# A change to a kernel

A Trainium2 kernel in raw Bass. Each change is traced through the code before it is run; then its result is given, and at the end why.

## The inputs

From the reference program:

~~~python
kernel_name = 'mk_gnn_ffn_d1_gnn_r8_ab80e1'
~~~

The reference program's inputs, by name, type and shape:

~~~text
x: float32 [12500, 256]
src: int32 [212500]
dst: int32 [212500]
edge_weight: float32 [212500]
L0_gnn_W: float32 [256, 256]
L0_gnn_b: float32 [256]
L0_ffn_Wr: float32 [256, 8]
L0_ffn_br: float32 [8]
L0_ffn_W1: float32 [8, 256, 256]
L0_ffn_b1: float32 [8, 256]
L0_ffn_g1: float32 [8, 256]
L0_ffn_be1: float32 [8, 256]
L0_ffn_m1: float32 [8, 256]
L0_ffn_v1: float32 [8, 256]
L0_ffn_W2: float32 [8, 256, 256]
L0_ffn_b2: float32 [8, 256]
L0_ffn_g2: float32 [8, 256]
L0_ffn_be2: float32 [8, 256]
L0_ffn_m2: float32 [8, 256]
L0_ffn_v2: float32 [8, 256]
L0_ffn_Wo: float32 [8, 256, 256]
L0_ffn_bo: float32 [8, 256]
~~~

## The kernel

This version passes the check below. Parts that the changes do not touch are left out, as marked.

~~~python
from contextlib import ExitStack
import concourse.bass as bass
from concourse import mybir
F32 = mybir.dt.float32
F32R = mybir.dt.float32r
I32 = mybir.dt.int32
ALU = mybir.AluOpType
ACT = mybir.ActivationFunctionType
AX_X = mybir.AxisListType.X
P = 128
D = 256
KT = D // P
E = 8
N = 12500
NE = 212500
NT = 125
TILES = N // NT
GT = 4
GN = GT * NT
G = TILES // GT
C = 18
WIN = C * P
PC = 3
PT = C // PC
PG = PT * GT
PS = PG // E
GR = 8
SR = 4
AHEAD = 2
LEAD = PG + PG // 2
ROWS = 125
COLS = NE // ROWS
XN = 5
XC = N // NT // XN
XB = 8
LN_EPS = 1e-5
BN_EPS = 1e-3
NPAR = 5
def gnn_experts(nc, x, src, dst, edge_weight, W, b, Wr, br, W1, b1, g1, be1, m1, v1,
                W2, b2, g2, be2, m2, v2, Wo, bo, out):
    xn_table = nc.dram_tensor("xn_table", [N, D], F32).ap()
    with ExitStack() as ctx:
        def sb(name, shape, dt=F32):
            return ctx.enter_context(nc.sbuf_tensor(name, shape, dt))
        def sem(name):
            return ctx.enter_context(nc.semaphore(name))
        with ExitStack() as early:
            xbuf = early.enter_context(nc.sbuf_tensor("xbuf", [P, XB, XN * D], F32))
            dstrows = early.enter_context(nc.sbuf_tensor("dstrows", [P, COLS], I32))
            below = early.enter_context(nc.sbuf_tensor("below", [P, COLS], F32))
            node_i = early.enter_context(nc.sbuf_tensor("node_i", [P, NT], I32))
            thr_i = early.enter_context(nc.sbuf_tensor("thr_i", [P, TILES], I32))
            thrp_i = early.enter_context(nc.sbuf_tensor("thrp_i", [P, 1], I32))
            row_hit = early.enter_context(nc.sbuf_tensor("row_hit", [P, TILES], F32))
            bn_row = [early.enter_context(nc.sbuf_tensor(f"bn_row{n}", [NPAR * E * KT, P], F32)) for n in (1, 2)]
            bn_col = [early.enter_context(nc.sbuf_tensor(f"bn_col{n}", [P, NPAR * E * KT], F32)) for n in (1, 2)]
        w_hi = [sb(f"w{n}_hi", [P, E, KT, D], F32R) for n in (1, 2, 3)]
        w_lo = [sb(f"w{n}_lo", [P, E, KT, D], F32R) for n in (1, 2, 3)]
        gw_hi = sb("gw_hi", [P, KT, D], F32R)
        gw_lo = sb("gw_lo", [P, KT, D], F32R)
        wr_sb = sb("wr_sb", [P, KT, E])
        wr_hi = sb("wr_hi", [P, KT, E], F32R)
        wr_lo = sb("wr_lo", [P, KT, E], F32R)
        bn_scale = [sb(f"bn_scale{n}", [P, E * KT]) for n in (1, 2)]
        bn_bias = [sb(f"bn_bias{n}", [P, E * KT]) for n in (1, 2)]
        b_row = sb("b_row", [1, D])
        br_row = sb("br_row", [1, E])
        bo_sb = sb("bo_sb", [E, D])
        ones = sb("ones", [P, P])
        ident = sb("ident", [P, P])
        node_f = sb("node_f", [P, NT])
        find = sb("find", [P, 8])
        first_i = sb("first_i", [P, 1], I32)
        row_i = sb("row_i", [P, 1], I32)
        starts = sb("starts", [1, TILES], I32)
        thr_f = sb("thr_f", [P, TILES])
# ... lines 77 to 87 left out
        x2_hi = sb("x2_hi", [P, KT, GN], F32R)
        x2_lo = sb("x2_lo", [P, KT, GN], F32R)
        agg_hi = sb("agg_hi", [P, KT, GN], F32R)
        agg_lo = sb("agg_lo", [P, KT, GN], F32R)
        x1 = sb("x1", [NT, GT, D])
        stat = sb("stat", [P, XN, 6])
        small = sb("small", [P, 2, 4, XN])
        eps = sb("eps", [P, 2])
        affine = sb("affine", [P, 2, XN * XC])
        probs = sb("probs", [NT, GT, E])
        psmall = sb("psmall", [NT, 2, GT])
        probs_t = sb("probs_t", [E, GT, NT])
        y = nat[0:NT, 0, :].rearrange("p (t d) -> p t d", t=GT)
        h_full = nat[:, 1, :].rearrange("p (k n) -> p k n", k=KT)[:, :, 0:GN]
        xn2 = nat[0:NT, 2, :].rearrange("p (t d) -> p t d", t=GT)
        agg = nat[0:NT, 3, :].rearrange("p (t d) -> p t d", t=GT)
        def ps(name):
            return ctx.enter_context(nc.psum_tensor(name, [P, 512], F32))
# ... lines 106 to 109 left out
        ps_mix = ps("ps_mix")
        s_small = sem("small_loaded")
# ... lines 112 to 126 left out
        s_starts = sem("starts_written")
        s_win = [sem(f"window_loaded{i}") for i in range(GT)]
        s_wraw = [sem(f"weights_loaded{i}") for i in range(2)]
        s_whi = sem("weights_hi_done")
        s_wlo = sem("weights_lo_done")
        s_bnt = sem("bn_transposed")
        s_bnvar = sem("bn_variances_there")
        s_bndev = sem("bn_deviations_done")
        s_bn = sem("bn_folded")
        s_setup = sem("dve_setup_step")
        s_step = sem("dve_step")
        s_gath = [sem(f"rows_gathered{i}") for i in range(GR)]
        s_go = sem("gather_may_start")
        s_hot = sem("onehot_built")
        s_piece = sem("piece_summed")
        s_aggn = sem("agg_copied")
        s_ta = sem("agg_transposed")
        s_tahi = sem("agg_hi_done")
        s_talo = sem("agg_lo_done")
        s_wp = sem("w_product_done")
        s_x1in = sem("x_tile_loaded")
# ... lines 148 to 151 left out
        s_x2hi = sem("x2_hi_done")
        s_x2lo = sem("x2_lo_done")
        s_lg = sem("logits_done")
        s_lgs = sem("logits_shifted")
        s_exp = sem("exp_done")
        s_prob = sem("probs_done")
        s_pt = sem("probs_transposed")
        s_pts = sem("probs_t_copied")
        s_bo = sem("bo_product_done")
        s_boy = sem("bo_added")
# ... lines 162 to 164 left out
        s_l2 = sem("layer2_done")
        s_h2 = sem("h2_hi_done")
        s_h2lo = sem("h2_lo_done")
        s_l3 = sem("layer3_done")
        s_y = sem("y_added")
        s_out = sem("y_stored")
        BODY_STEPS = 11
        FULL, NO_SECOND, LAST = (True, True, True), (True, False, True), (False, False, False)
        def group_loop(eng, body):
            with eng.Fori(0, G - 2) as g:
                body(g, FULL)
            body(G - 2, NO_SECOND)
            body(G - 1, LAST)
        def has_pieces(parts, s):
            return parts[0] if s < E // 2 else parts[1]
        block = ctx.enter_context(nc.Block())
        @block.sync
        def _(sp):
            sp.dma_start(first_i[0:ROWS, :], dst.rearrange("(r c) -> r c", c=COLS)[:, 0:1],
                         allow_slow_non_contiguous=True).then_inc(s_first, 16)
            x_v = x.rearrange("(p n) d -> p (n d)", p=NT)
            def load_x(c):
                if c >= XB:
                    sp.wait_ge(s_xout[c % XB], 16 * (c // XB))
                sp.dma_start(xbuf[0:NT, c % XB, :], x_v[:, c * XN * D:(c + 1) * XN * D]).then_inc(s_xin[c % XB], 16)
            for c in range(XB):
                load_x(c)
            for n, pars in enumerate(((b1, g1, be1, m1, v1), (b2, g2, be2, m2, v2))):
                for q, par in enumerate(pars):
                    sp.dma_start(bn_row[n][q * E * KT:(q + 1) * E * KT, :],
                                 par.rearrange("e (k p) -> (e k) p", p=P)).then_inc(s_small, 16)
            sp.dma_start(b_row[:], b.unsqueeze(0)).then_inc(s_small, 16)
            sp.dma_start(br_row[:], br.unsqueeze(0)).then_inc(s_small, 16)
            sp.dma_start(wr_sb[:], Wr.rearrange("(k p) e -> p k e", p=P)).then_inc(s_small, 16)
            sp.dma_start(bo_sb[:], bo).then_inc(s_small, 16)
            for c in range(XB, XC):
                load_x(c)
            sp.wait_ge(s_starts, 1)
            def load_window(tile, i):
                start = sp.value_load(starts[0:1, bass.ds(tile, 1)], min_val=0, max_val=NE - WIN)
                for to, of in ((idx, src), (win_dst, dst), (win_w, edge_weight)):
                    sp.dma_start(to[:, i, :], of[bass.ds(start, WIN)].rearrange("(p c) -> p c", c=C)
                                 ).then_inc(s_win[i], 16)
            for tile in range(GT):
                load_window(tile, tile)
            for n in range(13):
                if n >= 2:
                    sp.wait_ge(s_wlo, n - 1)
                if n == 0:
                    sp.dma_start(nat[:, 0, 0:KT * D].rearrange("p (k d) -> p k d", k=KT),
# ... lines 215 to 222 left out
            def load_x1(g):
                sp.dma_start(x1[:], x_t[bass.ds(g, 1)].rearrange("o p t d -> (o p) t d")).then_inc(s_x1in, 16)
            load_x1(0)
            for tile in range(GT, GT + 2 + AHEAD):
                sp.wait_ge(s_piece, PT * (tile - GT + 1))
                load_window(tile, tile % GT)
            def body(g, parts):
                for s in range(0, E, 2):
                    if parts == FULL:
                        tile = 2 + AHEAD + s // 2
                        sp.wait_ge(s_piece, PT * GT * g + PT * (tile + 1))
                        load_window(GT * g + GT + tile, tile % GT)
                    if parts[2] and s == 2:
                        sp.wait_ge(s_y, GT * E * g + GT)
                        load_x1(g + 1)
                sp.wait_ge(s_y, GT * E * g + GT * E)
                sp.dma_start(out_t[bass.ds(g, 1)].rearrange("o p t d -> (o p) t d"), y).then_inc(s_out, 16)
            group_loop(sp, body)
            sp.wait_ge(s_out, 16 * G)
        @block.gpsimd
        def _(pool):
# ... lines 244 to 258 left out
            for i in range(XB):
                pool.wait_ge(s_xout[i], 16 * len(range(i, XC, XB)))
            def gather(g, r, first=False):
                tile, u = r // PT, r % PT
                if u == 0:
                    pool.wait_ge(s_win[tile], 48 * g + 48)
                if not (first and r < GR):
                    pool.wait_ge(s_piece, PG * g + r - GR + 1)
                pool.sem_inc(s_go, 1)
                for c in range(PC):
                    pool.indirect_dma_start(out=gath[:, r % GR, c, :], out_offset=None, in_=xn_table,
                                            in_offset=bass.IndirectOffsetOnAxis(
                                                ap=idx[:, tile, u * PC + c:u * PC + c + 1], axis=0),
                                            ).then_inc(s_gath[r % GR], 16)
# ... lines 273 to 278 left out
        def _(act):
            xn_v = xn_table.rearrange("(p n) d -> p (n d)", p=NT)
            def deviations(n, half, wanted):
                act.wait_ge(s_var, wanted)
                nc.scalar.activation(small[0:NT, half, 3, 0:n], small[0:NT, half, 2, 0:n], ACT.Sqrt,
                                     bias=eps[0:NT, 0:1]).then_inc(s_dev, 1)
            deviations(XN, 0, 1)
            for c in range(XC):
# ... lines 287 to 289 left out
                for n in range(XN):
                    j = c * XN + n
                    last = nc.scalar.activation(xbuf[0:NT, c % XB, n * D:(n + 1) * D],
                                                xbuf[0:NT, c % XB, n * D:(n + 1) * D], ACT.Identity,
                                                bias=affine[0:NT, 1, j:j + 1], scale=affine[0:NT, 0, j:j + 1])
                last.then_inc(s_norm, 1)
                act.wait_ge(s_norm, c + 1)
                act.dma_start(xn_v[:, c * XN * D:(c + 1) * XN * D], xbuf[0:NT, c % XB, :]).then_inc(s_xout[c % XB], 16)
            for n in range(2):
                act.wait_ge(s_bnvar, n + 1)
                vv = bn_col[n][:, (NPAR - 1) * E * KT:]
                nc.scalar.activation(vv, vv, ACT.Sqrt, bias=eps[:, 1:2]).then_inc(s_bndev, 1)
            act.wait_ge(s_bn, 1)
            for i in range(XB):
                act.wait_ge(s_xout[i], 16 * len(range(i, XC, XB)))
            def weights_hi(n):
                act.wait_ge(s_wraw[n % 2], 16 * (n // 2 + 1))
                if n == 0:
                    nc.scalar.copy(gw_hi[:].rearrange("p k d -> p (k d)"), nat[:, 0, 0:KT * D]).then_inc(s_whi, 1)
                    return
                layer, pair = divmod(n - 1, 4)
                nc.scalar.copy(w_hi[layer][:, 2 * pair:2 * pair + 2].rearrange("p e k d -> p (e k d)"),
                               nat[:, n % 2, :]).then_inc(s_whi, 1)
            def copy_agg(tile, i):
                act.wait_ge(s_piece, PT * tile + PT)
                nc.scalar.copy(agg[:, i, :], ps_agg[0:NT, i % 2 * D:(i % 2 + 1) * D]).then_inc(s_aggn, 1)
            def split_hi(g, done, hi, out_sem, k):
                act.wait_ge(done, KT * g + k + 1)
                nc.scalar.copy(hi[:, k, :], ps_mix[:, 0:GN]).then_inc(out_sem, 1)
            def norm(g):
                act.wait_ge(s_ln2, g + 1)
                if not (isinstance(g, int) and g == 0):
                    act.wait_ge(s_t2, KT * g)
                for i in range(GT):
                    last = nc.scalar.activation(xn2[:, i, :], x1[:, i, :], ACT.Identity,
                                                bias=affine[0:NT, 1, i:i + 1], scale=affine[0:NT, 0, i:i + 1])
                last.then_inc(s_xn2, 1)
            for i in range(GT):
                for n in range(3 * i, 3 * i + 3):
# ... lines 329 to 337 left out
            for k in range(KT):
                split_hi(0, s_t2, x2_hi, s_x2hi, k)
            def hidden(g, s, layer, first):
                done, ps_in, hi, hi_done, lo_done, freed = (
                    (s_l1, ps_h1, h1_hi, s_h1, s_h1lo, s_l2), (s_l2, ps_h2, h2_hi, s_h2, s_h2lo, s_l3))[layer]
                for k in range(KT):
                    act.wait_ge(done, KT * (E * g + s) + k + 1)
                    if layer == 1:
                        act.wait_ge(s_h1lo, KT * (E * g + s) + k + 1)
                    elif not (first and s == 0):
                        act.wait_ge(s_h2lo, KT * (E * g + s - 1) + k + 1)
                    col = s * KT + k
                    nc.scalar.activation(h_full[:, k, :], ps_in[k][:, 0:GN], ACT.Relu,
                                         bias=bn_bias[layer][:, col:col + 1], scale=bn_scale[layer][:, col:col + 1])
                    if k == 0 and not (first and s == 0):
                        if layer == 0:
                            act.wait_ge(s_l2, KT * (E * g + s))
                        else:
                            act.wait_ge(s_l3, GT * (E * g + s))
                    nc.scalar.activation(hi[:, k, :], ps_in[k][:, 0:GN], ACT.Relu,
                                         bias=bn_bias[layer][:, col:col + 1],
                                         scale=bn_scale[layer][:, col:col + 1]).then_inc(hi_done, 1)
            def body(g, parts, first=False):
                def copy_done(s):
                    if has_pieces(parts, s) and s % 2 == 1:
                        i = (s // 2 + 2) % GT
                        if i == 0:
                            act.wait_ge(s_ta, KT * g + 2 * KT)
                        copy_agg(GT * g + GT + 2 + s // 2, i)
                for s in range(E):
                    hidden(g, s, 0, first)
                    if s < E - 1:
                        copy_done(s)
                    if s == 0:
                        act.wait_ge(s_lgs, g + 1)
                        nc.scalar.activation(probs[:], probs[:], ACT.Exp).then_inc(s_exp, 1)
                    if parts[2] and s == 4:
                        for k in range(KT):
                            split_hi(g + 1, s_ta, agg_hi, s_tahi, k)
                    if parts[2] and s == 5:
                        deviations(GT, 0, g + XC + 2)
                    if parts[2] and s == 6:
                        norm(g + 1)
                    if parts[2] and s == 7:
                        for k in range(KT):
                            split_hi(g + 1, s_t2, x2_hi, s_x2hi, k)
                    hidden(g, s, 1, first)
                copy_done(E - 1)
            body(0, FULL, first=True)
            with act.Fori(1, G - 2) as g:
                body(g, FULL)
            body(G - 2, NO_SECOND)
            body(G - 1, LAST)
        @block.vector
        def _(dve):
            steps = [0]
            def setup(ins):
                ins.then_inc(s_setup, 1)
                steps[0] += 1
                dve.wait_ge(s_setup, steps[0])
# ... lines 398 to 406 left out
            setup(v.tensor_scalar(find[0:TILES, 1:2], ps_mix[0:TILES, 0:1], -1.0, 0.0, ALU.add, ALU.max))
            v.tensor_copy(row_i[0:TILES, :], find[0:TILES, 1:2]).then_inc(s_row_i, 1)
            setup(v.tensor_copy(find[0:TILES, 2:3], thrp_i[0:TILES, :]))
            def layer_norm_stats(n, half, src_of, link):
                for m in range(n):
                    last = v.bn_stats(stat[0:NT, m, :], src_of(m))
                link(last)
                st = stat[0:NT, 0:n, :]
                sm = [small[0:NT, half, q, 0:n] for q in range(4)]
                v.tensor_tensor(sm[0], st[:, :, 1], st[:, :, 4], ALU.add)
                v.tensor_tensor(sm[1], st[:, :, 1], st[:, :, 4], ALU.subtract)
                link(v.tensor_tensor(sm[2], st[:, :, 2], st[:, :, 5], ALU.add))
                link(v.scalar_tensor_tensor(sm[3], sm[1], 0.25, sm[1], ALU.mult, ALU.mult))
                return v.scalar_tensor_tensor(sm[2], sm[2], 1.0 / D, sm[3], ALU.mult, ALU.add)
            def layer_norm_affine(n, half, j, link):
                sm = [small[0:NT, half, q, 0:n] for q in range(4)]
                link(v.reciprocal(affine[0:NT, 0, j:j + n], sm[3]))
                return v.scalar_tensor_tensor(affine[0:NT, 1, j:j + n], sm[0], -0.5, affine[0:NT, 0, j:j + n],
                                              ALU.mult, ALU.mult)
            for c in range(XC + 1):
                if c < XC:
                    dve.wait_ge(s_xin[c % XB], 16 * (c // XB + 1))
                    layer_norm_stats(XN, c % 2, lambda m: xbuf[0:NT, c % XB, m * D:(m + 1) * D],
                                     setup).then_inc(s_var, 1)
                if c > 0:
                    dve.wait_ge(s_dev, c)
                    layer_norm_affine(XN, (c - 1) % 2, (c - 1) * XN, setup).then_inc(s_stat, 1)
                if c == 4:
                    dve.wait_ge(s_dstrows, 16)
# ... lines 436 to 441 left out
                    dve.wait_ge(s_start_t, 1)
                    v.tensor_copy(starts[:], ps_mix[0:1, 0:TILES]).then_inc(s_starts, 1)
            dve.wait_ge(s_bnt, 1)
            for n in range(2):
                v.tensor_copy(bn_col[n][:], ps_mix[:, n * D:n * D + NPAR * E * KT]).then_inc(s_bnvar, 1)
                bb, gg, be, mm, vv = (bn_col[n][:, q * E * KT:(q + 1) * E * KT] for q in range(NPAR))
                dve.wait_ge(s_bndev, n + 1)
                setup(v.reciprocal(vv, vv))
                setup(v.tensor_tensor(bn_scale[n][:], gg, vv, ALU.mult))
                setup(v.tensor_tensor(bb, bb, mm, ALU.subtract))
                setup(v.tensor_tensor(bb, bb, bn_scale[n][:], ALU.mult))
                last = v.tensor_tensor(bn_bias[n][:], bb, be, ALU.add)
            last.then_inc(s_bn, 1)
            setup(v.tensor_copy(wr_hi[:], wr_sb[:]))
            setup(v.tensor_tensor(wr_lo[:], wr_sb[:], wr_hi[:].bitcast(F32), ALU.subtract))
            def stage(g, tile, i):
                dve.wait_ge(s_win[i], 48 * g + 48)
                return v.tensor_scalar(rel[:, i, :], win_dst[:, i, :], thr_f[:, bass.ds(tile, 1)], None, ALU.subtract)
            def onehot(q, r):
                i, u = r // PT % GT, r % PT
                dve.wait_ge(s_piece, q - SR + 1) if not (isinstance(q, int) and q < SR) else None
                for c in range(PC):
                    k = u * PC + c
                    last = v.tensor_scalar(hot[:, r % SR, c, :], node_f[:], rel[:, i, k:k + 1],
                                           win_w[:, i, k:k + 1], ALU.is_equal, ALU.mult)
                last.then_inc(s_hot, 1)
            def lo_half(lo, whole, hi, lo_done):
                v.tensor_tensor(lo, whole, hi.bitcast(F32), ALU.subtract).then_inc(lo_done, 1)
            def add_x1(g, i):
                dve.wait_ge(s_wp, 2 * g + i + 1)
                v.tensor_tensor(x1[:, 2 * i:2 * i + 2, :], ps_mix[0:NT, :].rearrange("p (t d) -> p t d", t=2),
                                x1[:, 2 * i:2 * i + 2, :], ALU.add).then_inc(s_x1, 1)
            weights_left = list(range(13))
            def split_weights():
                n = weights_left.pop(0)
                dve.wait_ge(s_whi, n + 1)
                if n == 0:
                    lo_half(gw_lo[:].rearrange("p k d -> p (k d)"), nat[:, 0, 0:KT * D],
                            gw_hi[:].rearrange("p k d -> p (k d)"), s_wlo)
                    return
                layer, pair = divmod(n - 1, 4)
                lo_half(w_lo[layer][:, 2 * pair:2 * pair + 2].rearrange("p e k d -> p (e k d)"), nat[:, n % 2, :],
                        w_hi[layer][:, 2 * pair:2 * pair + 2].rearrange("p e k d -> p (e k d)"), s_wlo)
            def pieces(tiles):
                for tile in tiles:
                    setup(stage(tile // GT, tile, tile % GT))
                    for u in range(PT):
                        onehot(tile * PT + u, tile * PT + u)
                        if weights_left and u < 3:
                            split_weights()
            pieces(range(GT))
            for k in range(KT):
                dve.wait_ge(s_tahi, k + 1)
                lo_half(agg_lo[:, k, :], ps_mix[:, 0:GN], agg_hi[:, k, :], s_talo)
            pieces(range(GT, GT + 1))
            dve.wait_ge(s_x1in, 16)
            for i in range(2):
                add_x1(0, i)
            dve.wait_ge(s_x1, 2)
            layer_norm_stats(GT, 0, lambda m: x1[:, m, :], setup).then_inc(s_var, 1)
            dve.wait_ge(s_dev, XC + 1)
            layer_norm_affine(GT, 0, 0, setup).then_inc(s_ln2, 1)
            pieces(range(GT + 1, GT + 2))
            setup(stage(1, GT + 2, 2))
            for q in range(LEAD, LEAD + PS):
                onehot(q, q)
            for k in range(KT):
                dve.wait_ge(s_x2hi, k + 1)
                lo_half(x2_lo[:, k, :], ps_mix[:, 0:GN], x2_hi[:, k, :], s_x2lo)
            def body(g, parts, base, first=False):
                done = [0]
                def link(ins):
                    ins.then_inc(s_step, 1)
                    done[0] += 1
                    dve.wait_ge(s_step, base + done[0])
                def hidden_lo(s, layer):
                    hi, lo, hi_done, lo_done = ((h1_hi, h1_lo, s_h1, s_h1lo), (h2_hi, h2_lo, s_h2, s_h2lo))[layer]
                    for k in range(KT):
                        dve.wait_ge(hi_done, KT * (E * g + s) + k + 1)
                        lo_half(lo[:, k, :], h_full[:, k, :], hi[:, k, :], lo_done)
                def add_y(e):
                    if e == 0:
                        if not first:
                            dve.wait_ge(s_out, 16 * g)
                    for i in range(GT):
                        dve.wait_ge(s_l3, GT * (E * g + e) + i + 1)
                        into = x1[:, i, :] if e == 0 else y[:, i, :]
                        v.scalar_tensor_tensor(y[:, i, :], ps_y[i % 2][0:NT, i // 2 * D:(i // 2 + 1) * D],
                                               probs[:, i, e:e + 1], into, ALU.mult, ALU.add).then_inc(s_y, 1)
                def softmax_shift():
                    dve.wait_ge(s_lg, g + 1)
                    logits = ps_mix[0:NT, 0:GT * E].rearrange("p (t e) -> p t e", e=E)
                    link(v.tensor_reduce(psmall[:, 0, :], logits, AX_X, ALU.max))
                    v.tensor_tensor(probs[:], logits, psmall[:, 0, :].unsqueeze(2).broadcast_to([NT, GT, E]),
                                    ALU.subtract).then_inc(s_lgs, 1)
                def softmax_scale():
                    dve.wait_ge(s_exp, g + 1)
                    link(v.tensor_reduce(psmall[:, 1, :], probs[:], AX_X, ALU.add))
                    link(v.reciprocal(psmall[:, 1, :], psmall[:, 1, :]))
                    v.tensor_tensor(probs[:], probs[:], psmall[:, 1, :].unsqueeze(2).broadcast_to([NT, GT, E]),
                                    ALU.mult).then_inc(s_prob, 1)
                def add_bo(i):
                    dve.wait_ge(s_bo, 2 * g + i + 1)
                    if i == 0:
                        dve.wait_ge(s_y, GT * E * g + 2 * GT)
                    v.tensor_tensor(y[:, 2 * i:2 * i + 2, :], ps_mix[0:NT, :].rearrange("p (t d) -> p t d", t=2),
                                    y[:, 2 * i:2 * i + 2, :], ALU.add).then_inc(s_boy, 1)
                def onehots(s):
                    if s % 2 == 0:
                        tile = 2 + s // 2
                        link(stage(g + 1 + tile // GT, GT * g + GT + tile, tile % GT))
                    for u in range(PS):
                        onehot(PG * g + LEAD + PS * s + u, LEAD + PS * s + u)
                for s in range(E):
                    hidden_lo(s, 0)
                    if s == 0:
                        softmax_shift()
                        softmax_scale()
                    if s > 0:
                        add_y(s - 1)
                    if s < E - 1 and has_pieces(parts, s + 1):
                        onehots(s + 1)
                    if s == 1:
                        dve.wait_ge(s_pt, g + 1)
                        v.tensor_copy(probs_t[:].rearrange("e t n -> e (t n)"), ps_mix[0:E, 0:GN]).then_inc(s_pts, 1)
                    if s == 2:
                        for i in range(2):
                            add_bo(i)
                        dve.wait_ge(s_boy, 2 * g + 2)
                    if parts[2] and s == 4:
                        for k in range(KT):
                            dve.wait_ge(s_tahi, KT * g + KT + k + 1)
                            lo_half(agg_lo[:, k, :], ps_mix[:, 0:GN], agg_hi[:, k, :], s_talo)
                    if parts[2] and s == 5:
                        dve.wait_ge(s_x1in, 16 * g + 32)
                        for i in range(2):
                            add_x1(g + 1, i)
                        dve.wait_ge(s_x1, 2 * g + 4)
                        layer_norm_stats(GT, 0, lambda m: x1[:, m, :], link).then_inc(s_var, 1)
                        dve.wait_ge(s_dev, g + XC + 2)
                        layer_norm_affine(GT, 0, 0, link).then_inc(s_ln2, 1)
                    if parts[2] and s == 7:
                        for k in range(KT):
                            dve.wait_ge(s_x2hi, KT * g + KT + k + 1)
                            lo_half(x2_lo[:, k, :], ps_mix[:, 0:GN], x2_hi[:, k, :], s_x2lo)
                    hidden_lo(s, 1)
                if parts == FULL:
                    onehots(E)
                add_y(E - 1)
                if parts == FULL:
                    assert done[0] == BODY_STEPS, done
# ... lines 593 to 599 left out
        def _(pe):
            mm = nc.tensor.matmul
            pe.wait_ge(s_hit, 1)
            mm(ps_mix[0:TILES, 0:1], row_hit[0:ROWS, :], ones[0:ROWS, 0:1], start=True, stop=True).then_inc(s_rows, 1)
            pe.wait_ge(s_start, 1)
            mm(ps_mix[0:1, 0:TILES], find[0:TILES, 5:6], ident[0:TILES, 0:TILES],
               start=True, stop=True).then_inc(s_start_t, 1)
            n_small = 2 * NPAR + 4
            pe.wait_ge(s_small, 16 * n_small)
            pe.wait_ge(s_starts, 1)
            rows = NPAR * E * KT
            for n in range(2):
                last = mm(ps_mix[:, n * D:n * D + rows], bn_row[n][:], ident[0:rows, 0:rows], start=True, stop=True)
            last.then_inc(s_bnt, 1)
            pe.wait_ge(s_bn, 1)
            def product(out, hi_l, lo_l, hi_r, lo_r, start=True, stop=True):
                mm(out, hi_l, hi_r, start=start, stop=False)
                mm(out, hi_l, lo_r, start=False, stop=False)
                return mm(out, lo_l, hi_r, start=False, stop=stop)
            def sum_piece(q, r, gathered):
                tile, u = r // PT, r % PT
                pe.wait_ge(s_gath[r % GR], gathered)
                pe.wait_ge(s_hot, q + 1)
                for c in range(PC):
                    last = mm(ps_agg[0:NT, tile % 2 * D:(tile % 2 + 1) * D], hot[:, r % SR, c, :],
                              gath[:, r % GR, c, :], start=(u == 0 and c == 0), stop=(u == PT - 1 and c == PC - 1))
                last.then_inc(s_piece, 1)
            def transpose_block(src_of, k, done):
                for i in range(GT):
                    last = nc.tensor.transpose(ps_mix[:, i * NT:(i + 1) * NT], src_of[:, i, k * P:(k + 1) * P],
                                               ident[0:NT, 0:NT])
                last.then_inc(done, 1)
            def w_product(i):
                for t in range(2):
                    tile = slice((2 * i + t) * NT, (2 * i + t + 1) * NT)
                    o = ps_mix[0:NT, t * D:(t + 1) * D]
                    mm(o, ones[0:1, 0:NT], b_row[:], start=True, stop=False)
                    for k in range(KT):
                        last = product(o, agg_hi[:, k, tile], agg_lo[:, k, tile], gw_hi[:, k, :], gw_lo[:, k, :],
                                       start=False, stop=k == KT - 1)
                last.then_inc(s_wp, 1)
            def gathered_count(g, r):
                return 16 * PC * (PG // GR) * g + 16 * PC * (r // GR + 1)
# ... lines 643 to 647 left out
            transpose_block(agg, 0, s_ta)
            pe.wait_ge(s_talo, 1)
            transpose_block(agg, 1, s_ta)
            for r in range(PG, PG + PT):
                sum_piece(r, r, gathered_count(0, r))
            pe.wait_ge(s_talo, 2)
            pe.wait_ge(s_wlo, 1)
            w_product(0)
            pe.wait_ge(s_x1, 1)
            w_product(1)
            pe.wait_ge(s_aggn, GT + 1)
            for r in range(PG + PT, LEAD):
                sum_piece(r, r, gathered_count(0, r))
            pe.wait_ge(s_xn2, 1)
            transpose_block(xn2, 0, s_t2)
            pe.wait_ge(s_x2lo, 1)
            transpose_block(xn2, 1, s_t2)
            pe.wait_ge(s_wlo, 13)
            def body(g, parts, first=False):
                def layer(s, n):
                    ps_o, hi, lo, done = ((ps_h1, x2_hi, x2_lo, s_l1), (ps_h2, h1_hi, h1_lo, s_l2))[n]
                    if n == 0 and s == 0:
                        pe.wait_ge(s_x2lo, KT * g + KT)
                    if n == 1:
                        pe.wait_ge(s_h1lo, KT * (E * g + s) + KT)
# ... lines 673 to 676 left out
                    for m in range(KT):
                        for k in range(KT):
                            cols = slice(m * P, (m + 1) * P)
                            last = product(ps_o[m][:, 0:GN], w_hi[n][:, s, k, cols], w_lo[n][:, s, k, cols],
                                           hi[:, k, :], lo[:, k, :], start=k == 0, stop=k == KT - 1)
                        last.then_inc(done, 1)
                def output(e):
                    pe.wait_ge(s_h2lo, KT * (E * g + e) + KT)
                    for i in range(GT):
                        if not (first and e == 0 and i < 2):
                            pe.wait_ge(s_y, GT * (E * g + e) + i - 1)
                        o = ps_y[i % 2][0:NT, i // 2 * D:(i // 2 + 1) * D]
                        tile = slice(i * NT, (i + 1) * NT)
                        for k in range(KT):
                            last = product(o, h2_hi[:, k, tile], h2_lo[:, k, tile], w_hi[2][:, e, k, :],
                                           w_lo[2][:, e, k, :], start=k == 0, stop=k == KT - 1)
                        last.then_inc(s_l3, 1)
                def sums(s):
                    if has_pieces(parts, s):
                        if s % 2 == 0:
                            pe.wait_ge(s_aggn, GT * g + GT + s // 2 + 2)
                        for u in range(PS):
                            r = LEAD + PS * s + u
                            sum_piece(PG * g + r, r, gathered_count(g, r))
                def logits():
                    for i in range(GT):
                        o = ps_mix[0:NT, i * E:(i + 1) * E]
                        tile = slice(i * NT, (i + 1) * NT)
                        mm(o, ones[0:1, 0:NT], br_row[:], start=True, stop=False)
                        for k in range(KT):
                            last = product(o, x2_hi[:, k, tile], x2_lo[:, k, tile], wr_hi[:, k, :], wr_lo[:, k, :],
                                           start=False, stop=k == KT - 1)
                    last.then_inc(s_lg, 1)
                def bo_product(i):
                    for t in range(2):
                        last = mm(ps_mix[0:NT, t * D:(t + 1) * D], probs_t[:, 2 * i + t, :], bo_sb[:],
                                  start=True, stop=True)
                    last.then_inc(s_bo, 1)
                for s in range(E):
                    layer(s, 0)
                    if s < E - 1:
                        sums(s)
                    if s == 0:
                        logits()
                    if s == 1:
                        pe.wait_ge(s_prob, g + 1)
                        for i in range(GT):
                            last = nc.tensor.transpose(ps_mix[0:E, i * NT:(i + 1) * NT], probs[:, i, :],
                                                       ident[0:NT, 0:NT])
                        last.then_inc(s_pt, 1)
                    if s == 2:
                        pe.wait_ge(s_pts, g + 1)
                        bo_product(0)
                    if parts[2] and s == 4:
                        pe.wait_ge(s_aggn, GT * g + 2 * GT)
                        transpose_block(agg, 0, s_ta)
                    if parts[2] and s == 5:
                        pe.wait_ge(s_talo, KT * g + 2 * KT)
                        w_product(0)
                    if parts[2] and s == 7:
# ... lines 737 to 740 left out
                    if s == 2:
                        pe.wait_ge(s_boy, 2 * g + 1)
                        bo_product(1)
                    if parts[2] and s == 4:
                        pe.wait_ge(s_talo, KT * g + KT + 1)
                        transpose_block(agg, 1, s_ta)
                    if parts[2] and s == 5:
                        pe.wait_ge(s_x1, 2 * g + 3)
                        w_product(1)
                    if parts[2] and s == 7:
                        pe.wait_ge(s_x2lo, KT * g + KT + 1)
                        transpose_block(xn2, 1, s_t2)
                    layer(s, 1)
# ... lines 754 to 760 left out
_INS = ["x", "src", "dst", "edge_weight", "L0_gnn_W", "L0_gnn_b", "L0_ffn_Wr", "L0_ffn_br", "L0_ffn_W1", "L0_ffn_b1",
        "L0_ffn_g1", "L0_ffn_be1", "L0_ffn_m1", "L0_ffn_v1", "L0_ffn_W2", "L0_ffn_b2", "L0_ffn_g2", "L0_ffn_be2",
        "L0_ffn_m2", "L0_ffn_v2", "L0_ffn_Wo", "L0_ffn_bo"]
def kernel(**inputs):
# ... lines 765 to 770 left out
    for name in _INS:
        a = _np.ascontiguousarray(inputs[name])
        arrays[f"in_{name}"] = a
        args.append(nc.dram_tensor(f"in_{name}", a.shape, _mybir.dt.from_np(a.dtype), kind="ExternalInput").ap())
    args.append(nc.dram_tensor("out_x", (N, D), F32, kind="ExternalOutput").ap())
# ... lines 776 to 779 left out
~~~

## The check

Each version is built for the chip and then run in the instruction-level simulator with its race detector on. The run must end, and the outputs must be finite and agree with the reference within bounds. A version can fail by a data race, a semaphore race, a deadlock, NaN or inf, wrong values, a read of memory that it has not written, or a refusal by the build. The simulator fills memory that was never written with NaN and refuses most reads of bytes that still belong to an earlier tile. The race detector takes semaphore waits and drains, with what follows from them, as order. Queue order serves between TensorE's matmuls and transposes, except in the row-tile case below; on another engine it does not order a compute instruction's write after an earlier compute instruction's read, whatever the distance. It also counts as data races, when nothing orders them, two engines on one PSUM bank and 32-partition quadrant, reads included; two matmuls from different row tiles of one tiling mode into one bank and quadrant; and two Pool instructions in which different Q7 cores both read or both write the same 16 partitions, the cores being counted from each operand's start partition. A wait on an engine's compute instruction covers its earlier compute instructions. Most reads of SBUF or PSUM bytes last written under another tensor's name are refused, padding included.

## Change 1, to the kernel above

~~~diff
--- before.py
+++ after.py
@@ -59,14 +59,18 @@
         gw_hi = sb("gw_hi", [P, KT, D], F32R)
         gw_lo = sb("gw_lo", [P, KT, D], F32R)
         wr_sb = sb("wr_sb", [P, KT, E])
-        wr_hi = sb("wr_hi", [P, KT, E], F32R)
-        wr_lo = sb("wr_lo", [P, KT, E], F32R)
+        wr_pair = sb("wr_pair", [P, KT, 2, E], F32R)
         bn_scale = [sb(f"bn_scale{n}", [P, E * KT]) for n in (1, 2)]
         bn_bias = [sb(f"bn_bias{n}", [P, E * KT]) for n in (1, 2)]
         b_row = sb("b_row", [1, D])
-        br_row = sb("br_row", [1, E])
+        b_half = sb("b_half", [1, 2, D], F32R)
+        b_pair = sb("b_pair", [2, D], F32R)
+        br_all = sb("br_all", [NT, E])
         bo_sb = sb("bo_sb", [E, D])
+        bo_half = sb("bo_half", [E, 2, D], F32R)
+        bo_three = sb("bo_three", [3 * E, D], F32R)
         ones = sb("ones", [P, P])
+        ones_r = sb("ones_r", [2, NT], F32R)
         ident = sb("ident", [P, P])
         node_f = sb("node_f", [P, NT])
         find = sb("find", [P, 8])
@@ -96,7 +100,9 @@
         affine = sb("affine", [P, 2, XN * XC])
         probs = sb("probs", [NT, GT, E])
         psmall = sb("psmall", [NT, 2, GT])
-        probs_t = sb("probs_t", [E, GT, NT])
+        probs_hi = sb("probs_hi", [NT, GT, E], F32R)
+        probs_three = sb("probs_three", [NT, GT, 3, E])
+        probs_t = sb("probs_t", [3 * E, GT, NT], F32R)
         y = nat[0:NT, 0, :].rearrange("p (t d) -> p t d", t=GT)
         h_full = nat[:, 1, :].rearrange("p (k n) -> p k n", k=KT)[:, :, 0:GN]
         xn2 = nat[0:NT, 2, :].rearrange("p (t d) -> p t d", t=GT)
@@ -133,6 +139,8 @@
         s_bnvar = sem("bn_variances_there")
         s_bndev = sem("bn_deviations_done")
         s_bn = sem("bn_folded")
+        s_halves = sem("b_bo_split")
+        s_stacked = sem("b_bo_stacked")
         s_setup = sem("dve_setup_step")
         s_step = sem("dve_step")
         s_gath = [sem(f"rows_gathered{i}") for i in range(GR)]
@@ -168,7 +176,7 @@
         s_l3 = sem("layer3_done")
         s_y = sem("y_added")
         s_out = sem("y_stored")
-        BODY_STEPS = 11
+        BODY_STEPS = 15
         FULL, NO_SECOND, LAST = (True, True, True), (True, False, True), (False, False, False)
         def group_loop(eng, body):
             with eng.Fori(0, G - 2) as g:
@@ -194,17 +202,22 @@
                     sp.dma_start(bn_row[n][q * E * KT:(q + 1) * E * KT, :],
                                  par.rearrange("e (k p) -> (e k) p", p=P)).then_inc(s_small, 16)
             sp.dma_start(b_row[:], b.unsqueeze(0)).then_inc(s_small, 16)
-            sp.dma_start(br_row[:], br.unsqueeze(0)).then_inc(s_small, 16)
+            sp.dma_start(br_all[:], br.unsqueeze(0).broadcast_to([NT, E])).then_inc(s_small, 16)
             sp.dma_start(wr_sb[:], Wr.rearrange("(k p) e -> p k e", p=P)).then_inc(s_small, 16)
             sp.dma_start(bo_sb[:], bo).then_inc(s_small, 16)
             for c in range(XB, XC):
                 load_x(c)
-            sp.wait_ge(s_starts, 1)
+            sp.wait_ge(s_halves, 1)
+            for to, of in ((b_pair[0:1, :], b_half[:, 0, :]), (b_pair[1:2, :], b_half[:, 1, :]),
+                           (bo_three[0:E, :], bo_half[:, 0, :]), (bo_three[E:2 * E, :], bo_half[:, 0, :]),
+                           (bo_three[2 * E:3 * E, :], bo_half[:, 1, :])):
+                sp.dma_start(to.bitcast(F32), of.bitcast(F32)).then_inc(s_stacked, 16)
             def load_window(tile, i):
                 start = sp.value_load(starts[0:1, bass.ds(tile, 1)], min_val=0, max_val=NE - WIN)
                 for to, of in ((idx, src), (win_dst, dst), (win_w, edge_weight)):
                     sp.dma_start(to[:, i, :], of[bass.ds(start, WIN)].rearrange("(p c) -> p c", c=C)
                                  ).then_inc(s_win[i], 16)
+            sp.wait_ge(s_starts, 1)
             for tile in range(GT):
                 load_window(tile, tile)
             for n in range(13):
@@ -374,14 +387,14 @@
                     if parts[2] and s == 4:
                         for k in range(KT):
                             split_hi(g + 1, s_ta, agg_hi, s_tahi, k)
-                    if parts[2] and s == 5:
+                    if parts[2] and s == 6:
                         deviations(GT, 0, g + XC + 2)
-                    if parts[2] and s == 6:
-                        norm(g + 1)
                     if parts[2] and s == 7:
                         for k in range(KT):
                             split_hi(g + 1, s_t2, x2_hi, s_x2hi, k)
                     hidden(g, s, 1, first)
+                    if parts[2] and s == 6:
+                        norm(g + 1)
                 copy_done(E - 1)
             body(0, FULL, first=True)
             with act.Fori(1, G - 2) as g:
@@ -452,8 +465,14 @@
                 setup(v.tensor_tensor(bb, bb, bn_scale[n][:], ALU.mult))
                 last = v.tensor_tensor(bn_bias[n][:], bb, be, ALU.add)
             last.then_inc(s_bn, 1)
-            setup(v.tensor_copy(wr_hi[:], wr_sb[:]))
-            setup(v.tensor_tensor(wr_lo[:], wr_sb[:], wr_hi[:].bitcast(F32), ALU.subtract))
+            v.tensor_copy(ones_r[:], ones[0:2, 0:NT])
+            v.tensor_copy(b_half[:, 0, :], b_row[:])
+            v.tensor_copy(bo_half[:, 0, :], bo_sb[:])
+            setup(v.tensor_copy(wr_pair[:, :, 0, :], wr_sb[:]))
+            v.tensor_tensor(b_half[:, 1, :], b_row[:], b_half[:, 0, :].bitcast(F32), ALU.subtract)
+            v.tensor_tensor(bo_half[:, 1, :], bo_sb[:], bo_half[:, 0, :].bitcast(F32), ALU.subtract)
+            setup(v.tensor_tensor(wr_pair[:, :, 1, :], wr_sb[:], wr_pair[:, :, 0, :].bitcast(F32), ALU.subtract))
+            v.tensor_copy(find[0:1, 6:7], find[0:1, 5:6]).then_inc(s_halves, 1)
             def stage(g, tile, i):
                 dve.wait_ge(s_win[i], 48 * g + 48)
                 return v.tensor_scalar(rel[:, i, :], win_dst[:, i, :], thr_f[:, bass.ds(tile, 1)], None, ALU.subtract)
@@ -530,20 +549,27 @@
                                                probs[:, i, e:e + 1], into, ALU.mult, ALU.add).then_inc(s_y, 1)
                 def softmax_shift():
                     dve.wait_ge(s_lg, g + 1)
-                    logits = ps_mix[0:NT, 0:GT * E].rearrange("p (t e) -> p t e", e=E)
-                    link(v.tensor_reduce(psmall[:, 0, :], logits, AX_X, ALU.max))
-                    v.tensor_tensor(probs[:], logits, psmall[:, 0, :].unsqueeze(2).broadcast_to([NT, GT, E]),
+                    halves = ps_mix[0:NT, 0:GT * 2 * E].rearrange("p (t h e) -> p t h e", h=2, e=E)
+                    bias = br_all[:].unsqueeze(1).broadcast_to([NT, GT, E])
+                    link(v.tensor_tensor(probs[:], halves[:, :, 0, :], bias, ALU.add))
+                    link(v.tensor_tensor(probs[:], halves[:, :, 1, :], probs[:], ALU.add))
+                    link(v.tensor_reduce(psmall[:, 0, :], probs[:], AX_X, ALU.max))
+                    v.tensor_tensor(probs[:], probs[:], psmall[:, 0, :].unsqueeze(2).broadcast_to([NT, GT, E]),
                                     ALU.subtract).then_inc(s_lgs, 1)
                 def softmax_scale():
                     dve.wait_ge(s_exp, g + 1)
                     link(v.tensor_reduce(psmall[:, 1, :], probs[:], AX_X, ALU.add))
                     link(v.reciprocal(psmall[:, 1, :], psmall[:, 1, :]))
-                    v.tensor_tensor(probs[:], probs[:], psmall[:, 1, :].unsqueeze(2).broadcast_to([NT, GT, E]),
-                                    ALU.mult).then_inc(s_prob, 1)
+                    link(v.tensor_tensor(probs[:], probs[:], psmall[:, 1, :].unsqueeze(2).broadcast_to([NT, GT, E]),
+                                         ALU.mult))
+                    link(v.tensor_copy(probs_hi[:], probs[:]))
+                    v.tensor_copy(probs_three[:, :, 0, :], probs_hi[:].bitcast(F32))
+                    v.tensor_copy(probs_three[:, :, 2, :], probs_hi[:].bitcast(F32))
+                    v.tensor_tensor(probs_three[:, :, 1, :], probs[:], probs_hi[:].bitcast(F32),
+                                    ALU.subtract).then_inc(s_prob, 1)
                 def add_bo(i):
                     dve.wait_ge(s_bo, 2 * g + i + 1)
-                    if i == 0:
-                        dve.wait_ge(s_y, GT * E * g + 2 * GT)
+                    dve.wait_ge(s_y, GT * E * g + (i + 1) * GT)
                     v.tensor_tensor(y[:, 2 * i:2 * i + 2, :], ps_mix[0:NT, :].rearrange("p (t d) -> p t d", t=2),
                                     y[:, 2 * i:2 * i + 2, :], ALU.add).then_inc(s_boy, 1)
                 def onehots(s):
@@ -552,38 +578,48 @@
                         link(stage(g + 1 + tile // GT, GT * g + GT + tile, tile % GT))
                     for u in range(PS):
                         onehot(PG * g + LEAD + PS * s + u, LEAD + PS * s + u)
+                def lo_of_agg(k):
+                    dve.wait_ge(s_tahi, KT * g + KT + k + 1)
+                    lo_half(agg_lo[:, k, :], ps_mix[:, 0:GN], agg_hi[:, k, :], s_talo)
+                def lo_of_x2(k):
+                    dve.wait_ge(s_x2hi, KT * g + KT + k + 1)
+                    lo_half(x2_lo[:, k, :], ps_mix[:, 0:GN], x2_hi[:, k, :], s_x2lo)
                 for s in range(E):
                     hidden_lo(s, 0)
                     if s == 0:
                         softmax_shift()
                         softmax_scale()
+                    if s == 2:
+                        add_bo(0)
+                        dve.wait_ge(s_boy, 2 * g + 1)
+                    if parts[2] and s == 4:
+                        lo_of_agg(0)
+                    if parts[2] and s == 5:
+                        dve.wait_ge(s_x1in, 16 * g + 32)
+                        add_x1(g + 1, 0)
+                    if parts[2] and s == 7:
+                        lo_of_x2(0)
                     if s > 0:
                         add_y(s - 1)
-                    if s < E - 1 and has_pieces(parts, s + 1):
-                        onehots(s + 1)
                     if s == 1:
                         dve.wait_ge(s_pt, g + 1)
-                        v.tensor_copy(probs_t[:].rearrange("e t n -> e (t n)"), ps_mix[0:E, 0:GN]).then_inc(s_pts, 1)
+                        v.tensor_copy(probs_t[:].rearrange("e t n -> e (t n)"), ps_mix[0:3 * E, 0:GN]).then_inc(s_pts, 1)
                     if s == 2:
-                        for i in range(2):
-                            add_bo(i)
+                        add_bo(1)
                         dve.wait_ge(s_boy, 2 * g + 2)
                     if parts[2] and s == 4:
-                        for k in range(KT):
-                            dve.wait_ge(s_tahi, KT * g + KT + k + 1)
-                            lo_half(agg_lo[:, k, :], ps_mix[:, 0:GN], agg_hi[:, k, :], s_talo)
+                        lo_of_agg(1)
                     if parts[2] and s == 5:
-                        dve.wait_ge(s_x1in, 16 * g + 32)
-                        for i in range(2):
-                            add_x1(g + 1, i)
+                        add_x1(g + 1, 1)
                         dve.wait_ge(s_x1, 2 * g + 4)
                         layer_norm_stats(GT, 0, lambda m: x1[:, m, :], link).then_inc(s_var, 1)
+                    if parts[2] and s == 6:
                         dve.wait_ge(s_dev, g + XC + 2)
                         layer_norm_affine(GT, 0, 0, link).then_inc(s_ln2, 1)
                     if parts[2] and s == 7:
-                        for k in range(KT):
-                            dve.wait_ge(s_x2hi, KT * g + KT + k + 1)
-                            lo_half(x2_lo[:, k, :], ps_mix[:, 0:GN], x2_hi[:, k, :], s_x2lo)
+                        lo_of_x2(1)
+                    if s < E - 1 and has_pieces(parts, s + 1):
+                        onehots(s + 1)
                     hidden_lo(s, 1)
                 if parts == FULL:
                     onehots(E)
@@ -633,7 +669,7 @@
                 for t in range(2):
                     tile = slice((2 * i + t) * NT, (2 * i + t + 1) * NT)
                     o = ps_mix[0:NT, t * D:(t + 1) * D]
-                    mm(o, ones[0:1, 0:NT], b_row[:], start=True, stop=False)
+                    mm(o, ones_r[:], b_pair[:], start=True, stop=False)
                     for k in range(KT):
                         last = product(o, agg_hi[:, k, tile], agg_lo[:, k, tile], gw_hi[:, k, :], gw_lo[:, k, :],
                                        start=False, stop=k == KT - 1)
@@ -652,6 +688,7 @@
                 sum_piece(r, r, gathered_count(0, r))
             pe.wait_ge(s_talo, 2)
             pe.wait_ge(s_wlo, 1)
+            pe.wait_ge(s_stacked, 16 * 5)
             w_product(0)
             pe.wait_ge(s_x1, 1)
             w_product(1)
@@ -700,16 +737,16 @@
                             sum_piece(PG * g + r, r, gathered_count(g, r))
                 def logits():
                     for i in range(GT):
-                        o = ps_mix[0:NT, i * E:(i + 1) * E]
+                        o = ps_mix[0:NT, i * 2 * E:(i + 1) * 2 * E]
                         tile = slice(i * NT, (i + 1) * NT)
-                        mm(o, ones[0:1, 0:NT], br_row[:], start=True, stop=False)
                         for k in range(KT):
-                            last = product(o, x2_hi[:, k, tile], x2_lo[:, k, tile], wr_hi[:, k, :], wr_lo[:, k, :],
-                                           start=False, stop=k == KT - 1)
+                            pair = wr_pair[:, k, :, :].rearrange("p h e -> p (h e)")
+                            mm(o, x2_hi[:, k, tile], pair, start=k == 0, stop=False)
+                            last = mm(o, x2_lo[:, k, tile], pair, start=False, stop=k == KT - 1)
                     last.then_inc(s_lg, 1)
                 def bo_product(i):
                     for t in range(2):
-                        last = mm(ps_mix[0:NT, t * D:(t + 1) * D], probs_t[:, 2 * i + t, :], bo_sb[:],
+                        last = mm(ps_mix[0:NT, t * D:(t + 1) * D], probs_t[:, 2 * i + t, :], bo_three[:],
                                   start=True, stop=True)
                     last.then_inc(s_bo, 1)
                 for s in range(E):
@@ -721,7 +758,8 @@
                     if s == 1:
                         pe.wait_ge(s_prob, g + 1)
                         for i in range(GT):
-                            last = nc.tensor.transpose(ps_mix[0:E, i * NT:(i + 1) * NT], probs[:, i, :],
+                            last = nc.tensor.transpose(ps_mix[0:3 * E, i * NT:(i + 1) * NT],
+                                                       probs_three[:, i, :, :].rearrange("p h e -> p (h e)"),
                                                        ident[0:NT, 0:NT])
                         last.then_inc(s_pt, 1)
                     if s == 2:
~~~

### Trace

1. Hunks in order.
- SBUF: `wr_pair` replaces `wr_hi/wr_lo`; new `b_half`, `b_pair`, `br_all`, `bo_half`, `bo_three`, `ones_r`, `probs_hi`, `probs_three`; `probs_t` grows to 24 partitions.
- New semaphores `s_halves`, `s_stacked`; `BODY_STEPS` 11 to 15.
- SP: broadcast load of `br_all`; wait `s_halves`, five SBUF-to-SBUF DMAs; `s_starts` wait moved down.
- ACT: `deviations` to s=6; `norm` after `hidden(g,6,1)`.
- DVE setup: hi/lo halves, then `s_halves`.
- DVE softmax rebuilt; `add_bo` wait becomes `(i+1)*GT`.
- DVE body: `add_bo(0)`, `lo_of_agg(0)`, `add_x1(.,0)`, `lo_of_x2(0)` before `add_y`; affine to s=6; `onehots` just before `hidden_lo(s,1)`.
- PE: `w_product` bias, `s_stacked` wait, `logits` 64 columns, 24-row transposes, `bo_three`.

2. Can the `s_halves` wait on SP close a cycle? DVE raises it after the x loop, `s_bnt` and the bn fold. From SP, all of these need only DMAs issued earlier (`s_first`, x loads, `s_small`); `s_starts` is raised by DVE. Window loads come later, and DVE first needs them at `stage`, which follows. No cycle. `s_stacked` takes 5×16 = 80 and the only wait is for 80. `s_small` still has 14 DMAs.

3. Space and names. `early` closes before `w_hi` is allocated, so the persistent tensors lie over the early ones: `xbuf` 8×5×256×4 = 40960, `dstrows` 6800, `below` 6800, `node_i` 500, `thr_i` 400, `thrp_i` 4, `row_hit` 400, `bn_row` 1024, `bn_col` 640, about 57.5 KB. `w_hi`+`w_lo` cover 98304 bytes, so every new tensor lies beyond the early region. Growth is 2048+1024+2048+1024+500+128+384 bytes, about 7 KiB. The total cannot be formed, since lines 77 to 87 are left out.

4. Setup reads. `b_row`, `bo_sb`, `wr_sb`, `br_all` are ordered by PE's `s_small` wait, then `s_bnt`, which DVE waits on. `ones` was read by PE before `s_bnt`, so its writer is ordered by that chain. The hi copies precede `setup(tensor_copy(wr_pair...))`, whose wait covers them before the subtracts. `find[0:1,5]` was written before `s_start`; column 6 is written by the last copy itself. `s_halves` on that last copy covers all halves, and `ones_r` reaches PE through `s_halves`, DMA, `s_stacked`. The stacking DMAs are bitcast to F32 on both sides, so no cast is asked of the SP queue.

5. Link count. Shift has 3, scale has 2+1+1 = 4, the stats have 3, affine has 1, and `stage` runs at s+1 = 2, 4, 6, 8 for 4. The sum is 15, equal to `BODY_STEPS`. The lines that form `base` are left out.

6. Logits. Per tile i, four matmuls write 16 columns; `start=True` is on the first only. Groups are sequential, and the Trainium skill (PSUM — Partial Sum Buffer) states that the first flag clears bits and not data, so finished tiles survive. Half 0 is x·hi and half 1 is x·lo; with the bias their sum is the logit. Each DVE add has one PSUM input. `probs_three` = [hi, lo, hi] against `bo_three` = [hi, hi, lo] gives hi·hi + lo·hi + hi·lo, and `ones_r`·`b_pair` gives b.

7. `probs` family write-after-read. The new first write of `probs` in group g+1 follows reads by `add_y(7)` of group g with no direct DVE wait. It waits on `s_lg`, which PE raises after `output(7)` of g in queue order if that call sits in the left-out tail. `output(7)` waits on `s_y` only for expert 6, and `layer`'s waits are partly left out. The printed lines do not settle this. The probs write sits at the same place as before, so the point is noted as open and unchanged by the diff. `probs_three` is read by PE transposes before `s_pt`, which DVE waits on at s=1, so it closes.

8. `add_bo(0)` at s=2, g=0, now before `add_y(1)`. It waits for `s_bo`≥1 and `s_y`≥4, met by `add_y(0)` at s=1. `s_boy`≥1 then orders `add_y(1)`. `add_bo(1)` waits for `s_y`≥8, the end of `add_y(1)`. `add_y(1)` needs `output(1)`, whose place is in lines 737 to 740 or 754 to 760, left out. In the passing code `add_y(1)` came before both `add_bo`, and PE waited on `s_boy` before `bo_product(1)`, so `output(s-1)` precedes that wait. No cycle arises. `bo_product(0)` precedes it as well. The same shape holds for `lo_of_agg(0)`: ACT `split_hi` k=0 needs `s_ta`≥3, raised by `transpose_block(agg,0)` before `output(3)`.

9. `ps_mix` bank at s=4. ACT copies k=0, then `s_tahi`, DVE reads, `s_talo`, PE writes k=1, ACT, DVE. The chain is serial. At s=5, `w_product(0)` waits on `s_talo` 2g+4 and `w_product(1)` on `s_x1` 2g+3. At s=7 the xn2 transpose needs `s_xn2` (wait left out), which follows `s_ln2` and so `add_x1(1)`. All ordered.

10. Moved `deviations`, affine and `norm`. DVE raises `s_var` at s=5. ACT at s=6 runs `hidden(6,0)`, `deviations`, `hidden(6,1)`, `norm`. DVE at s=6 runs `hidden_lo(6,0)`, `add_y(5)`, waits on `s_dev` ≥ g+27 (25 setup, 1 prologue, g+1), then affine. `norm` waits on `s_ln2`, raised before `hidden_lo(6,1)`. ACT `hidden(7,0)` needs `s_h2lo` of s=6, which DVE gives after `onehots(7)`. `small[0,3]` is rewritten only in the next group, after `s_dev`. `x1` is read by `norm` before `s_xn2`, and the next `load_x1` comes after `s_y` of the next group. The waits are satisfiable.

11. Late `onehots(s+1)`. PS = 24/8 = 3. They wait on `s_piece` ≥ q−3, that is the pieces of `sums(s)`, issued right after `layer(s,0)`. PE uses them in `sums(s+1)`, after `layer(s+1,0)`. The write-after-read on `rel` in `stage` and the `hot` slots keep their `s_piece` waits. ACT `copy_done(s)` waits on pieces of `sums(s)`, whose onehots were built at s−1 without needing ACT beyond `hidden(s-1,0)`. In the `NO_SECOND` and `LAST` trips the conditions are unchanged.

12. Operand legality. New float32r matmuls have K=2, M=125, N=256; K=128, N=16; and K=24, N=256. The free sizes are even and start partitions are 0. The bias matmul with K=2 shares a bank with K=128 products, a different tiling mode at row 0. `b_pair` and `bo_three` are read as float32r but last written by F32 DMAs. On whether the build accepts this, the Trainium skill does not say; this remains a risk that cannot be closed from the printed lines.

13. Weighing. No certain fault appears. The possible ones, in order met: a build refusal for space or for DMA-written float32r operands, then a race hidden in left-out waits. The riskiest new access is `add_bo(0)` on `y` ahead of `add_y(1)`, closed by `s_y` ≥ `GT*E*g + GT` before it and `dve.wait_ge(s_boy, 2*g+1)` after it. The version is expected to pass.

Verdict before the run: it passes the check (chance of passing: 66 in 100).

### Result

The version failed with a data race.

~~~text
RaceCondition: Single-core race (core 0)
WRITE(probs) without proper synchronization with prior op READ(probs) which is DVE instruction #596, but this WRITE is only synchronized with DVE instructions through #595.
Prior Instruction I-2986 : DVE TensorScalarPtr wait:S[layer3_done]>=31 out=[dt.float32@nat_set+512:[[4096, 125], [1, 256]]] in=[dt.float32@ps_ya_set+256:[[512, 125], [1, 256]], dt.float32@probs_set+23:[[32, 125], [1, 1]], dt.float32@nat_set+512:[[4096, 125], [1, 256]]] op0=AluOpType.mult reverse0=False op1=AluOpType.add reverse1=False apply_transpose=False is_tensor_scalar_addr=False is_scalar_tensor_tensor=True is_tensor_tensor_scan=False negate_second_output=False  update:S[y_added]++1
Current Instruction I-3009 : DVE TensorTensor wait:S[logits_done]>=R[DVE_tmp_3006] out=[dt.float32@probs_set:[[32, 125], [1, 32]]] in=[dt.float32@ps_mix_set:[[512, 125], [16, 4], [1, 8]], dt.float32@br_all_set:[[8, 125], [0, 4], [1, 8]]] op=AluOpType.add  update:S[dve_step]++1
~~~

## Trying a fix

The message sets the first add of `softmax_shift` in group 1 against DVE #596, which waits for `layer3_done` 31 and reads `probs` at offset 23: `add_y(7)` of group 0, i=2. `s_lg` brings order only through PE, and the `s_y` wait of `output(7)` at i=3 is 4*7+3-1 = 30. That count reaches i=1, #595, so the reads at i=2 and 3 stay open. Before the change the shift first wrote `psmall` under `link`, whose wait covered both reads before `probs` was written. The new `link(v.tensor_tensor(probs[:], halves[:, :, 0, :], bias, ALU.add))` writes `probs` at once; step 7 left this open but took it as unchanged. A repair must wait for all 32*g increments of `s_y` before that write, which is where the lost order belongs.

~~~diff
--- before.py
+++ after.py
@@ -549,4 +549,6 @@
                                                probs[:, i, e:e + 1], into, ALU.mult, ALU.add).then_inc(s_y, 1)
                 def softmax_shift():
+                    if not first:
+                        dve.wait_ge(s_y, GT * E * g)
                     dve.wait_ge(s_lg, g + 1)
                     halves = ps_mix[0:NT, 0:GT * 2 * E].rearrange("p (t h e) -> p t h e", h=2, e=E)
~~~

At group g exactly 32*g increments of `s_y` come from earlier groups, all issued by DVE before this wait, so it can be met and covers both open reads. Later increments follow the wait, so they bring no semaphore race. `BODY_STEPS` stays 15. The setup and group 0 ran without a report before this one; what remains is a second fault in later groups, in the last trips or in the values. The other moved writes have links or cross-engine waits before them. Chance of passing: 87 in 100.

The patched version passed the check.

The pass confirms that the missing cover on `probs` was the fault; the patched version was not run on a chip. The wait cures it. "A repair must wait for all 32*g increments" is too strong: a linked VectorE write placed first, as before the change, would also cover the reads. That `output(7)` stands before `s_lg` rests on left-out lines. With the wait, the first write of `probs` comes only after all of `add_y(7)`, as it did in the first kernel; the rest of the change stays.

## Why change 1 failed

The check's rule decides: off TensorE, queue order does not order a compute instruction's write after an earlier compute instruction's read. Before the change the `s_step` wait after the first `tensor_reduce` was on a later VectorE instruction, and a wait on an engine's compute instruction covers its earlier compute instructions. Harm on a chip is not settled: the Trainium skill (VectorE: DVE Perf Modes) measures stale reads after a write on one engine, and the hazard here is a write after a read.

The trace in hindsight. Step 7 stood on the fault and let it go. It noted "no direct DVE wait", then closed with "The probs write sits at the same place as before, so the point is noted as open and unchanged by the diff." That was assumed without comparing old and new lines: the diff moves the first write of `probs` from after a `link(...)` to before any.

Its count was also wrong. It has `output(7)` wait "on `s_y` only for expert 6", but `GT * (E * g + e) + i - 1` gives 27 to 30 for e = 7 in group 0. That reaches tiles 0 and 1 of expert 7 and stops short of 32.

Step 13's "No certain fault appears" inherited the error. Its other risks, space and DMA-written float32r operands, did not arise: the patched version keeps those lines and passes.

Three smaller statements were false without bearing on the result. Step 10 gives the wait on `s_dev` as g+27 with 25 from setup; `XC = N // NT // XN` is 20, so `g + XC + 2` is g+22 (20 setup, 1 prologue, g+1).

Step 11 says the one-hots behind `copy_done(s)` need nothing of ACT beyond `hidden(s-1,0)`. Those built in trip 0 also follow the wait on `s_exp`, and, now that `onehots` comes late, those built in trips 4 and 6 follow the waits on `s_tahi` and `s_dev`. ACT does that work in the same trip, before the next trip's `copy_done`, so no cycle follows.

Step 11 also takes the waits `s_piece` ≥ q−3 of `onehots(s+1)` as the pieces of `sums(s)`. With q = 24g + 36 + 3(s+1) + u, u = 0 waits only for the end of the pieces before `sums(s)`, and u = 1 and 2 wait for its first and second piece.

To carry over. When a change reorders a chain of instructions on an engine other than TensorE inside a loop body, find the new first write of each reused buffer and check that a semaphore wait or a drain before it covers the previous trip's last reads on the same engine. A wait on an unrelated earlier instruction may have been the only cover.
